# A change to a kernel

A Trainium2 kernel in raw Bass. Each change is traced through the code before it is run; then its result is given, and at the end why.

## The inputs

From the reference program:

~~~python
kernel_name = 'mk_lm_tower_d1_tok_ids256_r4_29c906'
~~~

The reference program's inputs, by name, type and shape:

~~~text
x: int32 [8, 512]
L0_tok_token_emb: float32 [8000, 64]
L0_tok_instr_emb: float32 [1024, 64]
L0_tok_arg_emb: float32 [1024, 64]
L0_tok_gamma: float32 [64]
L0_tok_beta: float32 [64]
L0_attn_Wcq: float32 [64, 96]
L0_attn_q_norm_w: float32 [96]
L0_attn_Wq_nope: float32 [96, 512]
L0_attn_Wq_rope: float32 [96, 1024]
L0_attn_Wckv: float32 [64, 32]
L0_attn_kv_norm_w: float32 [32]
L0_attn_Wk_nope: float32 [32, 512]
L0_attn_Wv: float32 [32, 512]
L0_attn_Wk_rope: float32 [64, 64]
L0_attn_W_imp: float32 [64, 1]
L0_attn_Wsel_k: float32 [64, 1536]
L0_attn_Wsel_v: float32 [64, 512]
L0_attn_Wwin_k: float32 [64, 1536]
L0_attn_Wwin_v: float32 [64, 512]
L0_attn_Wgate: float32 [64, 3]
L0_attn_Wproj: float32 [512, 64]
L0_ffn_router_w: float32 [8, 64]
L0_ffn_w1: float32 [8, 64, 64]
L0_ffn_b1: float32 [8, 64]
L0_ffn_w2: float32 [8, 64, 64]
L0_ffn_b2: float32 [8, 64]
~~~

## The kernel

This version passes the check below. Parts that the changes do not touch are left out, as marked.

~~~python
import concourse.bass as bass
from concourse import mybir
from contextlib import ExitStack
B, T, C = 8, 512, 64
P = 128
NT = T // P
TILES = B * NT
NH, NOPE, ROPE, VD = 16, 32, 64, 32
HD = NOPE + ROPE
CQ, CKV = 96, 32
KEEP = 128
QW = NOPE + ROPE + NOPE
LAT = CQ + CKV + ROPE
LATP = LAT + NOPE
NE = 8
NEXT_ID = 5
NEG = -3.0e38
PARTS = [(0, 4), (4, 6), (6, B)]
PARTS_FFN = [(0, 5), (5, B)]
PSCALE = 2.0 ** 15
K_ID, K_MASK, K_COS, K_SIN, K_IOTA, K_TRI, K_END = 0, 128, 384, 704, 1024, 1152, 1216
ARGS = ["x", "L0_tok_token_emb", "L0_tok_instr_emb", "L0_tok_arg_emb", "L0_tok_gamma", "L0_tok_beta",
# ... lines 23 to 26 left out
def tower(nc, d, out):
    fp32, bf16, fp16, i32 = mybir.dt.float32, mybir.dt.bfloat16, mybir.dt.float16, mybir.dt.int32
    ALU, ACT, AX = mybir.AluOpType, mybir.ActivationFunctionType, mybir.AxisListType
    ds = bass.ds
    ctx = ExitStack()
    with ctx:
        def sb(name, shape, dt=fp32):
            return ctx.enter_context(nc.sbuf_tensor(name, shape, dt))
        def ps(name, shape):
            return ctx.enter_context(nc.psum_tensor(name, shape, fp32))
        def sem(name):
            return ctx.enter_context(nc.semaphore(name))
        cst = sb("cst", [P, K_END])
        ident = cst[:, K_ID:K_ID + P]
# ... lines 41 to 109 left out
        kk = [sb(f"kk{i}", [P, 5, P]) for i in range(2)]
        work = big[:].rearrange("p a n -> p (a n)")
        NPR, NRT, NOB = 7 * P, 2 * 5 * ROPE, NT * 3 * VD
        pr = [work[:, i * NPR:(i + 1) * NPR] for i in range(2)]
        pT = [work[:, (2 + i) * NPR:(3 + i) * NPR].bitcast(fp16).rearrange("p (c n) -> p c n", c=2) for i in range(2)]
# ... lines 115 to 118 left out
        qT = [sb(f"qT{i}", [P, T]) for i in range(2)]
        kwT = [sb(f"kwT{i}", [P, T]) for i in range(2)]
        ksT = [sb(f"ksT{i}", [P, KEEP]) for i in range(2)]
# ... lines 122 to 137 left out
        S = [ps(f"S{i}", [P, 1024]) for i in range(2)]
        PT = ps("PT", [P, 1024])
        O = ps("O", [P, 512])
        X = ps("X", [P, 512])
        s = {n: sem(n) for n in [
            "ld_x", "ld_cst", "ld_w", "ld_wimp", "gathered0", "gathered1", "gathered2", "kconst",
            "dve_chain", "pool_chain", "act_chain", "pe_chain",
            "pos_ready", "posT", "idx_ready", "emb_summed", "var_ready", "std_ready", "xn_ready",
            "xnT_psum", "xnT_sb", "lat_psum", "lat_sb", "lat_rsqrt", "lat_done", "imp_sb", "imp_psum", "rank_ready", "rank_psum", "rank_sb",
            "gsum_psum", "gexp_in", "gexp_out", "wq_scaled", "wT_psum", "wT_sb", "wabs_psum", "wabs_sb",
            "phaseA", "zero_rows", "wrow_ready", "wbound_psum", "wv_scaled", "wqk_split", "x_low", "x_rows", "x_sel", "ones_col",
            "ld_lat", "ld_rank", "ld_xnT", "onehot_ready", "k1_moved",
            "v_psum", "v_act", "v_dve", "v_high", "v_split",
            "scores_ready", "max_ready", "probs_ready", "pT_psum", "pT_hi", "pT_sb", "pv_done", "comb_done",
            "coef_chain", "osum_part", "osum_done",
            "x_ready", "x_evac", "rope_tmp", "rope_q", "rope_k",
            "oT_psum", "oT_act", "oT_dve", "attn_psum", "h_done",
            "t2_psum", "t2_sb", "rl_psum", "rexp_in", "rexp_out", "comb_ready", "pairsel_ready", "cT_psum", "cT_sb",
            "ffn_h", "ffn_gelu", "ffn_cb", "ffn_hs", "ffn_y", "ffn_yT", "ffn_back", "ffn_out1", "ffn_out", "stored"]}
        block = ctx.enter_context(nc.Block())
        class Chain:
            def __init__(self, eng, name):
                self.eng, self.sem, self.n = eng, s[name], 0
            def link(self, ins):
                ins.then_inc(self.sem, 1)
                self.n += 1
                self.eng.wait_ge(self.sem, self.n)
        VBANK = [S[0][:, 0:512], S[0][:, 512:1024], S[1][:, 0:512], S[1][:, 512:1024]]
        TBANK = [X[0:C, :], S[0][0:C, 0:512]]
        LEAD = ["cq", "k1", "qp0", "qp1", "sel", "kp0", "kp1", "qT0", "kT0", "sT0", "qT1"]
        NX = (NH - 2) * 5 + 2 + len(LEAD)
        def x_index(p, kind):
            return 5 * p + ["sT", "kT", "qp", "kp", "qT"].index(kind)
        def x_lead(kind):
            return LEAD.index(kind) - len(LEAD)
        def xbase(b):
            return b * NX + len(LEAD)
        def kblocks(t):
            return (t + 1) * P, KEEP, (P if t == 0 else 2 * P)
        @block.sync
        def _(sp):
            def ld(dst, src, name):
                sp.dma_start(dst, src).then_inc(s[name], 16)
# ... lines 181 to 216 left out
            def load_latents(b):
                sp.dma_start(lat_b[:], lat_all[:, ds(b * NT, NT), :]).then_inc(s["ld_lat"], 16)
                sp.dma_start(xn_b[:], xn_all[:, ds(b * NT * C, NT * C)].rearrange("p (t c) -> p t c", t=NT)).then_inc(s["ld_lat"], 16)
            def load_ranks(b):
                sp.dma_start(rank_b[:], rankT[:, ds(b, 1), :].rearrange("p a t -> p (a t)")).then_inc(s["ld_rank"], 16)
            def load_rows(b):
                sp.dma_start(xnT_b[0:C], xnT_all[0:C, ds(b * T, T)]).then_inc(s["ld_xnT"], 16)
# ... lines 224 to 227 left out
            with sp.Fori(0, B - 1) as b:
                sp.wait_ge(s["x_ready"], xbase(b) + x_lead("sel") + 1)
                load_latents(b + 1)
                load_ranks(b + 1)
                sp.wait_ge(s["x_ready"], xbase(b) + x_index(NH - 3, "kp") + 1)
                load_rows(b + 1)
            out_v = out.rearrange("b (t p) c -> b p t c", p=P)
# ... lines 235 to 240 left out
        def _(g):
# ... lines 242 to 245 left out
            for i in range(2):
                g.memset(kk[i][:, :, 0:NOPE], 0.0).then_inc(s["kconst"], 1)
            g.memset(lat_all[:, :, LAT:LATP], 0.0).then_inc(s["kconst"], 1)
            for i in range(2):
# ... lines 250 to 254 left out
            for b in range(B):
                for t in range(NT):
                    for a in range(3):
                        r = (b * NT + t) * C
                        g.indirect_dma_start(
                            out=big[:, a, r:r + C], out_offset=None, in_=tables[a],
                            in_offset=bass.IndirectOffsetOnAxis(ap=idx[:, a, t, b:b + 1], axis=0),
                        ).then_inc(s[f"gathered{[b_lo <= b < b_hi for b_lo, b_hi in PARTS].index(True)}"], 16)
            kr = lat_all[:, :, CQ + CKV:LAT].rearrange("p (b t) r -> p b t r", b=B)
            hf, hb = ROPE // 2, B // 2
# ... lines 265 to 278 left out
            for lo, hi, f in ((0, CQ, st[:, 2, 0:TILES]), (CQ, P, st[:, 2, TILES:])):
                g.tensor_tensor(lat_all[:, :, lo:hi], lat_all[:, :, lo:hi],
                                f.unsqueeze(2).to_broadcast([P, TILES, hi - lo]), ALU.mult).then_inc(s["lat_done"], 1)
            def rope(src, tmp, done, tiles, base_tmp):
                v = src[:, 0:tiles, NOPE:HD]
                g.tensor_tensor(tmp[:, 0, 0:tiles, :], v, cos5[:, 0:tiles, :], ALU.mult)
                g.tensor_tensor(tmp[:, 1, 0:tiles, :], v, sin5[:, 0:tiles, :], ALU.mult).then_inc(s["rope_tmp"], 1)
                g.wait_ge(s["rope_tmp"], base_tmp)
                hf = ROPE // 2
                g.tensor_tensor(src[:, 0:tiles, NOPE:NOPE + hf], tmp[:, 0, 0:tiles, 0:hf], tmp[:, 1, 0:tiles, hf:ROPE], ALU.subtract)
                g.tensor_tensor(src[:, 0:tiles, NOPE + hf:HD], tmp[:, 0, 0:tiles, hf:ROPE], tmp[:, 1, 0:tiles, 0:hf], ALU.add).then_inc(done, 1)
            def rope_q(par, b, hh, x):
                g.wait_ge(s["x_evac"], x + 2)
                rope(qs[par], rt[0], s["rope_q"], NT, b * (2 * NH) + hh * 2 + 1)
            def rope_k(par, b, hh, x):
                g.wait_ge(s["x_evac"], x + 2)
                rope(kk[par], rt[1], s["rope_k"], 5, b * (2 * NH) + hh * 2 + 2)
            def branch_sum(par, b, hh):
                g.wait_ge(s["comb_done"], b * NH + hh + 2)
                g.wait_ge(s["osum_done"], b * NH + hh + 2)
                g.tensor_tensor(osum[:], obr[par][:, :, 0, :], obr[par][:, :, 1, :], ALU.add).then_inc(s["osum_part"], 1)
                g.wait_ge(s["osum_part"], b * NH + hh + 1)
                g.tensor_tensor(o_b[:, :, ds(hh * VD, VD)], osum[:], obr[par][:, :, 2, :], ALU.add).then_inc(s["osum_done"], 1)
            def split_values(par, b, hh):
                V = vall[:, :, ds(hh * VD, VD)]
                g.tensor_copy(vh[par][:, 0, :, 0:VD], V).then_inc(s["v_high"], 1)
                g.wait_ge(s["v_high"], b * NH + hh + 1)
                g.nop(nofuse=True)
                g.tensor_tensor(vh[par][:, 1, :, 0:VD], V, vh[par][:, 0, :, 0:VD], ALU.subtract).then_inc(s["v_split"], 1)
            def split_first(b):
                g.wait_ge(s["v_act"], b * 5 + 5)
                g.wait_ge(s["v_dve"], b * 4 + 4)
                g.nop(nofuse=True)
                split_values(0, b, 0)
            rope_q(0, 0, 0, xbase(0) + x_lead("qp0"))
            rope_k(0, 0, 0, xbase(0) + x_lead("kp0"))
            rope_q(1, 0, 1, xbase(0) + x_lead("qp1"))
            rope_k(1, 0, 1, xbase(0) + x_lead("kp1"))
            split_first(0)
            def heads(b):
                with g.Fori(0, NH // 2 - 1) as hp:
                    for par in range(2):
                        split_values(1 - par, b, hp * 2 + (par + 1))
                        rope_q(par, b, hp * 2 + (par + 2), xbase(b) + hp * 10 + x_index(par, "qp"))
                        rope_k(par, b, hp * 2 + (par + 2), xbase(b) + hp * 10 + x_index(par, "kp"))
                        branch_sum(par, b, hp * 2 + par)
            with g.Fori(0, B - 1) as b:
                heads(b)
                split_values(1, b, NH - 1)
                branch_sum(0, b, NH - 2)
                rope_q(0, b + 1, 0, xbase(b + 1) + x_lead("qp0"))
                rope_k(0, b + 1, 0, xbase(b + 1) + x_lead("kp0"))
                rope_q(1, b + 1, 1, xbase(b + 1) + x_lead("qp1"))
                branch_sum(1, b, NH - 1)
                rope_k(1, b + 1, 1, xbase(b + 1) + x_lead("kp1"))
                split_first(b + 1)
            heads(B - 1)
            split_values(1, B - 1, NH - 1)
            branch_sum(0, B - 1, NH - 2)
            branch_sum(1, B - 1, NH - 1)
        @block.scalar
        def _(act):
            def copy(dst, src):
                return nc.scalar.activation(dst, src, ACT.Copy)
            act.sem_inc(s["x_evac"], 1)
            act.sem_inc(s["probs_ready"], 2)
            k = 0
            for b_lo, b_hi in PARTS:
                n = (b_hi - b_lo) * NT
                for _i in range(2):
                    k += 1
                    act.wait_ge(s["var_ready"], k)
                    nc.scalar.activation(st[:, 1, 0:n], st[:, 0, 0:n], ACT.Sqrt).then_inc(s["std_ready"], 1)
                for b in range(b_lo, b_hi):
                    act.wait_ge(s["xnT_psum"], b + 1)
                    copy(xnT_all[0:C, b * T:(b + 1) * T], TBANK[b % 2]).then_inc(s["xnT_sb"], 1)
                for b in range(b_lo, b_hi):
                    for k2 in range(2):
                        act.wait_ge(s["lat_psum"], 2 * b + k2 + 1)
                        src = [S[1], PT][b % 2][:, 512 * k2:512 * k2 + 2 * (LAT + 3)].rearrange("p (t c) -> p t c", t=2)
                        n = b * NT + 2 * k2
                        for t in range(2):
                            row = (n + t) // NT if (n + t) // NT < 7 else 8
                            sq = vall[:, row, (n + t) % NT * P:(n + t) % NT * P + P]
                            nc.scalar.activation(sq[:, 0:CQ], src[:, t, 0:CQ], ACT.Square, accum_out=st[:, 5, n + t:n + t + 1])
                            nc.scalar.activation(sq[:, CQ:P], src[:, t, CQ:P], ACT.Square,
                                                 accum_out=st[:, 5, TILES + n + t:TILES + n + t + 1])
                        copy(gl_all[:, n:n + 2, :], src[:, :, LAT:LAT + 3])
                        copy(lat_all[:, n:n + 2, 0:LAT], src[:, :, 0:LAT]).then_inc(s["lat_sb"], 1)
            act.wait_ge(s["var_ready"], 2 * len(PARTS) + 1)
            nc.scalar.activation(st[:, 1, :], st[:, 0, :], ACT.Sqrt).then_inc(s["std_ready"], 1)
            act.wait_ge(s["gexp_in"], 1)
            nc.scalar.activation(gate_all[:], gate_all[:], ACT.Exp).then_inc(s["gexp_out"], 1)
            def evac(dst, src, x):
                act.wait_ge(s["x_ready"], x + 1)
                copy(dst, src).then_inc(s["x_evac"], 1)
            def evac_q(par, x):
                act.wait_ge(s["x_ready"], x + 1)
                nc.scalar.activation(qs[par][:], X[:, 0:512].rearrange("p (t q) -> p t q", t=NT), ACT.Copy,
                                     scale=qkinv[:, 0:1]).then_inc(s["x_evac"], 1)
            def evac_k(par, x):
                act.wait_ge(s["x_ready"], x + 1)
                nc.scalar.activation(kk[par][:, :, NOPE:P], X[:, 0:5 * HD].rearrange("p (t q) -> p t q", t=5), ACT.Copy,
                                     scale=qkinv[:, 1:2]).then_inc(s["x_evac"], 1)
            def probs(u, t, b, U):
                n1, n2, n3 = kblocks(t)
                par = u % 2
                act.wait_ge(s["max_ready"], U + 3)
                act.wait_ge(s["pT_psum"], U + 1)
                for k, (lo, n) in enumerate(((0, n1), (4 * P, n2), (5 * P, n3))):
                    last = nc.scalar.activation(pr[par][:, lo:lo + n], zs[par][:, lo:lo + n], ACT.Exp,
                                                bias=negm[par][:, k:k + 1], scale=-1.0)
                last.then_inc(s["probs_ready"], 1)
            def take_hi(u, t, U):
                par = u % 2
                n1, n2, n3 = kblocks(t)
                act.wait_ge(s["pT_psum"], U + 3)
                act.wait_ge(s["pv_done"], U + 1)
                for lo, n in ((0, n1), (4 * P, P + n3)):
                    nc.scalar.activation(pT[par][:, 0, lo:lo + n], PT[:, lo:lo + n], ACT.Copy, scale=PSCALE).then_inc(s["pT_hi"], 1)
            def turn(b, U, xb, p, last, nxt=None):
                for t in range(NT):
                    u = p * NT + t
                    if t == 0 and last < 2:
                        evac(ksT[1 - p][:], X[:, 0:KEEP], xb + x_index(0, "sT"))
                        evac(kwT[1 - p][:], X[:, 0:T], xb + x_index(0, "kT"))
                    if t == 1 and last < 1:
                        evac_q(p, xb + x_index(0, "qp"))
                    if t == 2 and last < 1:
                        evac_k(p, xb + x_index(0, "kp"))
                    if t == 3 and last < 1:
                        evac(qT[p][:], X[:, 0:T], xb + x_index(0, "qT"))
                    if nxt is not None and last in (1, 2):
                        lead(LEAD[:7], (t - 1 if last == 1 else t + 3), nxt)
                    if last < 2 or t < 3:
                        take_hi(u + 1, (t + 1) % NT, U + t + 1)
                    if nxt is not None and last == 2 and t >= 2:
                        if t == 2:
                            act.wait_ge(s["v_split"], b * NH + NH)
                        value(b + 1, (t - 2) * 2)
                    if last < 2 or t < 1:
                        probs(u + 3, (t + 3) % NT, b, U + t + 3)
            def value(b, i):
                act.wait_ge(s["v_psum"], b * 9 + i + 1)
                copy(vall[:, i, :], VBANK[i % 4]).then_inc(s["v_act"], 1)
            def lead(kinds, i, nxt):
                if not 0 <= i < len(kinds):
                    return
                kind = kinds[i]
                x = nxt + LEAD.index(kind)
                if kind == "cq":
                    evac(cqT[0:CQ, 0, :], X[0:CQ, 0:T], x)
                elif kind == "k1":
                    evac(k1n[:], X[:, 0:T], x)
                elif kind == "sel":
                    evac(selxT[0:C], X[0:C, 0:KEEP], x)
                elif kind[:2] == "qp":
                    evac_q(int(kind[2]), x)
                elif kind[:2] == "kp":
                    evac_k(int(kind[2]), x)
            def behind(b, nxt, U, first):
                def attended(c):
                    act.wait_ge(s["oT_psum"], (b - 1) * 4 + c + 1)
                    copy(oT[:, c, :], PT[:, 0:512]).then_inc(s["oT_act"], 1)
                evac(qT[0][:], X[:, 0:T], nxt + LEAD.index("qT0"))
                value(b, 4)
                evac(kwT[0][:], X[:, 0:T], nxt + LEAD.index("kT0"))
                value(b, 6)
                evac(ksT[0][:], X[:, 0:KEEP], nxt + LEAD.index("sT0"))
                value(b, 8)
                evac(qT[1][:], X[:, 0:T], nxt + LEAD.index("qT1"))
                if not first:
                    attended(0)
                probs(0, 0, b, U)
                if not first:
                    attended(2)
                probs(1, 1, b, U + 1)
                take_hi(0, 0, U)
                probs(2, 2, b, U + 2)
            for i in range(7):
                lead(LEAD, i, 0)
            value(0, 0)
            value(0, 2)
            behind(0, 0, 0, True)
            def heads(b):
                with act.Fori(0, NH // 2 - 1) as hp:
                    for p in range(2):
                        turn(b, b * (NH * NT) + hp * 8 + p * NT, xbase(b) + hp * 10 + p * 5, p, 0)
            def last_heads(b, nxt):
                for p in range(2):
                    turn(b, b * (NH * NT) + (NH - 2 + p) * NT, xbase(b) + (NH - 2 + p) * 5, p, 1 + p, nxt)
            with act.Fori(0, B - 1) as b:
                heads(b)
                nxt = xbase(b + 1) - len(LEAD)
                last_heads(b, nxt)
                behind(b + 1, nxt, (b + 1) * (NH * NT), False)
            heads(B - 1)
            last_heads(B - 1, None)
            for c in range(0, 4, 2):
                act.wait_ge(s["oT_psum"], (B - 1) * 4 + c + 1)
                copy(oT[:, c, :], PT[:, 0:512]).then_inc(s["oT_act"], 1)
            for b in range(B):
                for i, (b_lo, b_hi) in enumerate(PARTS_FFN):
                    if b == (0, 2)[i]:
                        act.wait_ge(s["var_ready"], 2 * len(PARTS) + 2 + i)
                        n = (b_hi - b_lo) * NT
                        nc.scalar.activation(st[:, 1, 0:n], st[:, 0, 0:n], ACT.Sqrt).then_inc(s["std_ready"], 1)
                act.wait_ge(s["t2_psum"], b + 1)
                copy(xnT_all[0:C, b * T:(b + 1) * T], TBANK[b % 2])
                copy(xnT_all[C:P, b * T:(b + 1) * T], TBANK[b % 2]).then_inc(s["t2_sb"], 1)
            act.wait_ge(s["rexp_in"], 1)
            nc.scalar.activation(scr[:, 0:TILES * NE], scr[:, 0:TILES * NE], ACT.Exp).then_inc(s["rexp_out"], 1)
            for b in range(B):
                act.wait_ge(s["cT_psum"], b + 1)
                copy(cT_all[:, b * T:(b + 1) * T], PT[0:3 * NE, (b % 2) * 512:(b % 2) * 512 + 512]).then_inc(s["cT_sb"], 1)
            def gelus(b):
                for c in range(4):
                    act.wait_ge(s["ffn_h"], b * 4 + c + 1)
                    act.wait_ge(s["ffn_hs"], b * 4 + c + 1)
                    nc.scalar.activation(hT[c], S[c // 2][:, (c % 2) * 512:(c % 2) * 512 + 512], ACT.Gelu,
                                         bias=b1[:, c:c + 1]).then_inc(s["ffn_gelu"], 1)
            def take_y(b, first):
                act.wait_ge(s["ffn_y"], b + 1)
                if not first:
                    act.wait_ge(s["ffn_back"], b)
                copy(yT, O[0:C, :]).then_inc(s["ffn_yT"], 1)
            gelus(0)
            gelus(1)
# ... lines 507 to 512 left out
        def _(dve):
            v = nc.vector
            ch = Chain(dve, "dve_chain")
            L = ch.link
# ... lines 517 to 587 left out
            def bc(ap, shape):
                return ap.to_broadcast(shape)
            def rsqrt(n, k):
                a, r, y, z = (st[:, i, 0:n] for i in (0, 1, 2, 3))
                dve.wait_ge(s["std_ready"], k)
                L(v.reciprocal(y, r))
                L(v.tensor_tensor(z, y, y, ALU.mult))
                L(v.tensor_tensor(z, z, a, ALU.mult))
                L(v.tensor_scalar(z, z, -0.5, 1.5, ALU.mult, ALU.add))
                L(v.tensor_tensor(y, y, z, ALU.mult))
# ... lines 598 to 621 left out
            def latent_factors():
                dve.wait_ge(s["lat_sb"], 2 * B)
                v.tensor_scalar(st[:, 0, 0:TILES], st[:, 5, 0:TILES], 1.0 / CQ, 1e-6, ALU.mult, ALU.add)
                v.tensor_scalar(st[:, 0, TILES:], st[:, 5, TILES:], 1.0 / CKV, 1e-6, ALU.mult, ALU.add).then_inc(s["var_ready"], 1)
                rsqrt(2 * TILES, 2 * len(PARTS) + 1)
                dve.sem_inc(s["lat_rsqrt"], 1)
            def gates_in():
                dve.wait_ge(s["gsum_psum"], 1)
                L(v.tensor_reduce(gate_all[:], O[:, 0:TILES * 3].rearrange("p (b t g) -> p b g t", b=B, t=NT), op=ALU.add, axis=AX.X))
                L(v.tensor_reduce(st[:, 4, 0:B], gate_all[:], op=ALU.max, axis=AX.X))
                L(v.tensor_tensor(gate_all[:], gate_all[:], bc(st[:, 4, 0:B].unsqueeze(2), [P, B, 3]), ALU.subtract))
                v.tensor_scalar(gate_all[:], gate_all[:], 1.0 / T, None, ALU.mult).then_inc(s["gexp_in"], 1)
            def gates_out():
                dve.wait_ge(s["gexp_out"], 1)
                L(v.tensor_reduce(st[:, 4, 0:B], gate_all[:], op=ALU.add, axis=AX.X))
                L(v.reciprocal(st[:, 5, 0:B], st[:, 4, 0:B]))
                L(v.tensor_scalar(st[:, 5, 0:B], st[:, 5, 0:B], vscale[:, 0:1], None, ALU.mult))
                L(v.tensor_tensor(gate_all[:], gate_all[:], bc(st[:, 5, 0:B].unsqueeze(2), [P, B, 3]), ALU.mult))
            def low_cq(x):
                dve.wait_ge(s["x_evac"], x + 2)
                v.scalar_tensor_tensor(cqT[0:CQ, 1, :], X[0:CQ, 0:T], 1.0, cqT[0:CQ, 0, :], ALU.mult, ALU.subtract).then_inc(s["x_low"], 1)
            def split_rows(b):
                dve.wait_ge(s["ld_xnT"], b * 16 + 16)
                v.tensor_copy(xh[0:C], xnT_b[0:C]).then_inc(s["x_rows"], 1)
                dve.wait_ge(s["x_rows"], b * 2 + 1)
                v.tensor_tensor(xh[C:P], xnT_b[0:C], xh[0:C], ALU.subtract).then_inc(s["x_rows"], 1)
            def split_selected(b, x):
                dve.wait_ge(s["x_evac"], x + 2)
                v.tensor_copy(selh[0:C], selxT[0:C]).then_inc(s["x_sel"], 1)
                dve.wait_ge(s["x_sel"], b * 2 + 1)
                v.tensor_tensor(selh[C:P], selxT[0:C], selh[0:C], ALU.subtract).then_inc(s["x_sel"], 1)
# ... lines 653 to 674 left out
            def maxima(u, t, U):
                par = u % 2
                n1, n2, n3 = kblocks(t)
                dve.wait_ge(s["scores_ready"], U + 1)
                dve.wait_ge(s["probs_ready"], U + 1)
                dve.nop(nofuse=True)
                for k, (lo, n, m) in enumerate(((0, n1, mask_c[:, T - n1:T]), (4 * P, n2, mask_c[:, 0:n2]),
                                                (5 * P, n3, mask_w[:, 2 * P - n3:2 * P]))):
                    z = S[par][:, lo:lo + n]
                    last = v.tensor_tensor_reduce(out=zs[par][:, lo:lo + n], in0=z, in1=m, scale=-1.0, scalar=3.0e38, op0=ALU.add, op1=ALU.min,
                                                  accum_out=negm[par][:, k:k + 1])
                last.then_inc(s["max_ready"], 1)
            def take_lo(u, t, U):
                par = u % 2
                n1, n2, n3 = kblocks(t)
                for k, (lo, n) in enumerate(((0, n1), (4 * P, P + n3))):
                    dve.wait_ge(s["pT_hi"], 2 * U + k + 1)
                    last = v.scalar_tensor_tensor(pT[par][:, 1, lo:lo + n], PT[:, lo:lo + n], PSCALE, pT[par][:, 0, lo:lo + n],
                                                  ALU.mult, ALU.subtract)
                last.then_inc(s["pT_sb"], 1)
            def combine(par, b, H):
                dve.wait_ge(s["pv_done"], H * NT + 6)
                o3 = O[:, 0:NT * 3 * (VD + 1)].rearrange("p (a d) -> p a d", d=VD + 1)
                v.reciprocal(rinv[:].rearrange("p t k -> p (t k)").unsqueeze(2), o3[:, :, VD:VD + 1]).then_inc(s["coef_chain"], 1)
                dve.wait_ge(s["coef_chain"], H * 2 + 1)
                v.tensor_tensor(coef[:], rinv[:], bc(gate_all[:, ds(b, 1), :], [P, NT, 3]), ALU.mult).then_inc(s["coef_chain"], 1)
                dve.wait_ge(s["coef_chain"], H * 2 + 2)
                dve.wait_ge(s["osum_done"], H + 1)
                v.tensor_tensor(obr[par][:].rearrange("p t k d -> p (t k) d"),
                                o3[:, :, 0:VD],
                                bc(coef[:].rearrange("p t k -> p (t k)").unsqueeze(2), [P, NT * 3, VD]),
                                ALU.mult).then_inc(s["comb_done"], 1)
            def value(b, i):
                dve.wait_ge(s["v_psum"], b * 9 + i + 1)
                v.tensor_copy(vall[:, i, :], VBANK[i % 4]).then_inc(s["v_dve"], 1)
            def turn(b, H, p, last, nxt=None):
                U = H * NT
                for t in range(NT):
                    u = p * NT + t
                    if nxt is not None and last == 1 and t == 1:
                        low_cq(nxt + LEAD.index("cq"))
                    if nxt is not None and last == 1 and t == 3:
                        split_rows(b + 1)
                    if nxt is not None and last == 2 and t == 2:
                        split_selected(b + 1, nxt + LEAD.index("sel"))
                    if last < 2 or t < 1:
                        maxima(u + 3, (t + 3) % NT, U + t + 3)
                    if last < 2 or t < 3:
                        take_lo(u + 1, (t + 1) % NT, U + t + 1)
                    if nxt is not None and last == 2 and t >= 2:
                        if t == 2:
                            dve.wait_ge(s["v_split"], H + 1)
                        value(b + 1, (t - 2) * 2 + 1)
                combine(p, b, H)
            def mark_selected(b):
                dve.wait_ge(s["ld_rank"], b * 16 + 16)
                v.tensor_tensor(onehot[:], bc(iota_row.unsqueeze(1), [P, NT, KEEP]),
                                bc(rank_b[:].unsqueeze(2), [P, NT, KEEP]), ALU.is_equal).then_inc(s["onehot_ready"], 1)
            def attended(b, c):
                dve.wait_ge(s["oT_psum"], b * 4 + c + 1)
                v.tensor_copy(oT[:, c, :], PT[:, 512:1024]).then_inc(s["oT_dve"], 1)
            def residual(b):
                dve.wait_ge(s["attn_psum"], b + 1)
                hb = h_all[:, ds(b * (NT * C), NT * C)]
                v.tensor_tensor(hb, O[:, 0:NT * C], hb, ALU.add).then_inc(s["h_done"], 1)
            def behind(b, U, first):
                dve.wait_ge(s["x_evac"], xbase(b) + x_lead("k1") + 2)
                v.tensor_copy(k1T[:], k1n[:]).then_inc(s["k1_moved"], 1)
                value(b, 5)
                value(b, 7)
                if not first:
                    attended(b - 1, 1)
                maxima(0, 0, U)
                if not first:
                    attended(b - 1, 3)
                maxima(1, 1, U + 1)
                if not first:
                    residual(b - 1)
                maxima(2, 2, U + 2)
                take_lo(0, 0, U)
# ... lines 755 to 760 left out
            def heads(b):
                with dve.Fori(0, NH // 2 - 1) as hp:
                    turn(b, b * NH + hp * 2, 0, 0)
                    turn(b, b * NH + hp * 2 + 1, 1, 0)
# ... lines 765 to 778 left out
            for i, (b_lo, b_hi) in enumerate(PARTS_FFN):
                layernorm(xn_all, h_all, 2 * len(PARTS) + 2 + i, b_lo * NT, b_hi * NT).then_inc(s["xn_ready"], 1)
            n = TILES * NE
            e3 = scr[:, 0:n].rearrange("p (n e) -> p n e", e=NE)
# ... lines 783 to 824 left out
            def expert_scale(b):
                for c in range(4):
                    dve.wait_ge(s["ffn_cb"], b * 4 + c + 1)
                    dve.wait_ge(s["ffn_gelu"], b * 4 + c + 1)
                    v.tensor_tensor(hs[c], hT[c], PT[:, (c % 2) * 512:(c % 2) * 512 + 512], ALU.mult).then_inc(s["ffn_hs"], 1)
            def finish(b, y):
                dve.wait_ge(s["ffn_back"], b + 1)
                v.tensor_tensor(y, X[:, 0:NT * C], xn_all[:, ds(b * (NT * C), NT * C)], ALU.add).then_inc(s["ffn_out1"], 1)
                dve.wait_ge(s["ffn_out1"], b + 1)
                hb = h_all[:, ds(b * (NT * C), NT * C)]
                v.tensor_tensor(hb, y, hb, ALU.add).then_inc(s["ffn_out"], 1)
# ... lines 836 to 841 left out
        def _(pe):
# ... lines 843 to 864 left out
            pe.wait_ge(s["wrow_ready"], 1)
            mm(PT[:, 0:3], ones[:], wrow[:, 7:10], start=True, stop=True).then_inc(s["wbound_psum"], 1)
            def transposes(name, sb_name, b_lo=0, b_hi=B, behind_evac=None):
                for b in range(b_lo, b_hi):
                    if b >= 2:
                        pe.wait_ge(s[sb_name], b - 1)
                    for t in range(NT):
                        n_ = (b * NT + t) * C
                        last = tp(TBANK[b % 2][:, t * P:(t + 1) * P], xn_all[:, n_:n_ + C], ident)
                    last.then_inc(s[name], 1)
                    if behind_evac is not None and b >= 1:
                        pe.wait_ge(s[sb_name], b)
                        behind_evac(b - 1)
# ... lines 878 to 898 left out
            mm(O[:, 0:TILES * 3], ones[:], gl_all[:].rearrange("p n g -> p (n g)"), start=True, stop=True).then_inc(s["gsum_psum"], 1)
            def x_wait(x):
                pe.wait_ge(s["x_evac"], x + 1)
            def q_proj(h, x):
                x_wait(x)
                pe.nop(nofuse=True)
                for t in range(NT):
                    for c, a in ((0, 0), (0, 1), (1, 0)):
                        last = mm(X[:, t * QW:(t + 1) * QW], cqT[:, c, t * P:(t + 1) * P],
                                  wqh[:, a].rearrange("c h q -> c (h q)")[:, ds(h * QW, QW)], start=(c + a == 0), stop=(c == 1))
                last.then_inc(s["x_ready"], 1)
            def k_proj(h, x):
                x_wait(x)
                pe.nop(nofuse=True)
                for t in range(NT):
                    for a in range(2):
                        mm(X[:, t * HD:(t + 1) * HD], xh[:, t * P:(t + 1) * P],
                           wkw[:, a].rearrange("c h q -> c (h q)")[:, ds(h * HD, HD)], start=(a == 0), stop=(a == 1))
                for a in range(2):
                    last = mm(X[:, NT * HD:5 * HD], selh[:], wks[:, a].rearrange("c h q -> c (h q)")[:, ds(h * HD, HD)],
                              start=(a == 0), stop=(a == 1))
                last.then_inc(s["x_ready"], 1)
            def q_turn(par, x, H):
                x_wait(x)
                pe.wait_ge(s["rope_q"], H + 1)
                for t in range(NT):
                    last = tp(X[:, t * P:(t + 1) * P], qs[par][:, t, :], ident)
                last.then_inc(s["x_ready"], 1)
            def k_turn(par, x, H):
                x_wait(x)
                pe.wait_ge(s["rope_k"], H + 1)
                for t in range(NT):
                    last = tp(X[:, t * P:(t + 1) * P], kk[par][:, t, :], ident)
                last.then_inc(s["x_ready"], 1)
            def s_turn(par, x, H):
                x_wait(x)
                pe.wait_ge(s["rope_k"], H + 1)
                tp(X[:, 0:P], kk[par][:, 4, :], ident).then_inc(s["x_ready"], 1)
            def lead(kind, b, nxt):
                x = nxt + LEAD.index(kind)
                if kind == "cq":
                    x_wait(x)
                    pe.wait_ge(s["ld_lat"], b * 32 + 32)
                    for t in range(NT):
                        last = tp(X[0:CQ, t * P:(t + 1) * P], lat_b[:, t, 0:CQ], ident)
                    last.then_inc(s["x_ready"], 1)
                elif kind == "k1":
                    x_wait(x)
                    pe.wait_ge(s["x_low"], b + 1)
                    for t in range(NT):
                        last = tp(X[:, t * P:(t + 1) * P], lat_b[:, t, CQ:LATP], ident)
                    last.then_inc(s["x_ready"], 1)
                elif kind == "sel":
                    x_wait(x)
                    pe.wait_ge(s["onehot_ready"], b + 1)
                    for t in range(NT):
                        last = mm(X[0:C, 0:KEEP], xn_b[:, t, :], onehot[:, t, :], start=(t == 0), stop=(t == NT - 1))
                    last.then_inc(s["x_ready"], 1)
                elif kind[:2] == "qp":
                    q_proj(int(kind[2]), x)
                elif kind[:2] == "kp":
                    pe.wait_ge(s["ld_xnT"], b * 16 + 16)
                    pe.wait_ge(s["x_rows"], b * 2 + 2)
                    pe.wait_ge(s["x_sel"], b * 2 + 2)
                    k_proj(int(kind[2]), x)
            def scores(u, t, par, U):
                pe.wait_ge(s["max_ready"], U + 1)
                z = S[u % 2]
                n1, n2, n3 = kblocks(t)
                q = qT[par][:, t * P:(t + 1) * P]
                mm(z[:, 0:n1], q, k1T[:, 0:n1], start=True, stop=True)
                mm(z[:, 4 * P:5 * P], q, ksT[par][:], start=True, stop=True)
                mm(z[:, 5 * P:5 * P + n3], q, kwT[par][:, (t + 1) * P - n3:(t + 1) * P], start=True, stop=True).then_inc(s["scores_ready"], 1)
            def turn_probs(u, t, U):
                pe.wait_ge(s["probs_ready"], U + 3)
                pe.wait_ge(s["pT_sb"], U + 1)
                n1, n2, n3 = kblocks(t)
                src = pr[u % 2]
                for lo in list(range(0, n1, P)) + list(range(4 * P, 5 * P + n3, P)):
                    last = tp(PT[:, lo:lo + P], src[:, lo:lo + P], ident)
                last.then_inc(s["pT_psum"], 1)
            def values(u, t, p, U, first):
                pe.wait_ge(s["pT_sb"], U + 2)
                if t == 0:
                    pe.wait_ge(s["comb_done"], first + 1)
                    pe.wait_ge(s["v_split"], first + 1)
                w = pT[u % 2]
                for k, (blocks, v0) in enumerate((([0, 1, 2, 3][:t + 1], 0), ([4], 8),
                                                  ([5] if t == 0 else [5, 6], 4 + max(t - 1, 0)))):
                    o = O[:, (t * 3 + k) * (VD + 1):(t * 3 + k + 1) * (VD + 1)]
                    parts = [(i, c, a) for i in range(len(blocks)) for c, a in ((0, 0), (0, 1), (1, 0))]
                    for j, (i, c, a) in enumerate(parts):
                        last = mm(o, w[:, c, blocks[i] * P:(blocks[i] + 1) * P],
                                  vh[p][:, a, v0 + i, :],
                                  start=(j == 0), stop=(j == len(parts) - 1))
                last.then_inc(s["pv_done"], 1)
            def turn(h, H, xb, p, last, b=None, nxt=None):
                U = H * NT
                for t in range(NT):
                    u = p * NT + t
                    if last < 2 and t == 0:
                        s_turn(1 - p, xb + x_index(0, "sT"), H + 1)
                    if last < 1 and t == 1:
                        q_proj(h + 2, xb + x_index(0, "qp"))
                    if last < 1 and t == 2:
                        k_proj(h + 2, xb + x_index(0, "kp"))
                    if last < 1 and t == 3:
                        q_turn(p, xb + x_index(0, "qT"), H + 2)
                    i = t - 1 if last == 1 else t + 3
                    if nxt is not None and 0 <= i < 7:
                        lead(LEAD[i], b, nxt)
                    if last < 2 or t < 1:
                        if t == 1:
                            pe.wait_ge(s["x_evac"], xb + x_index(0, "kT") + 2)
                        scores(u + 3, (t + 3) % NT, p if t < 1 else 1 - p, U + t + 3)
                    if last < 2 and t == 0:
                        k_turn(1 - p, xb + x_index(0, "kT"), H + 1)
                    if last < 2 or t < 3:
                        turn_probs(u + 1, (t + 1) % NT, U + t + 1)
                    if nxt is not None and last == 2 and t >= 2:
                        value(b, (t - 2) * 2)
                        value(b, (t - 2) * 2 + 1)
                    values(u, t, p, U + t, H)
            def value(b, i):
                if i >= 4 and i % 2 == 0:
                    pe.wait_ge(s["v_act"], b * 5 + (i - 4) // 2 + 1)
                if i >= 4 and i % 2 == 1:
                    pe.wait_ge(s["v_dve"], b * 4 + (i - 5) // 2 + 1)
                if i < 4:
                    lhs, rhs = k1n[:, i * P:(i + 1) * P], wv[:]
                elif i < 8:
                    lhs, rhs = xnT_b[:, (i - 4) * P:(i - 3) * P], wvw[:]
                else:
                    lhs, rhs = selxT[:], wvs[:]
                mm(VBANK[i % 4], lhs, rhs, start=True, stop=True).then_inc(s["v_psum"], 1)
            def behind(b, nxt, H, first):
                def attended(c):
                    if c >= 2:
                        pe.wait_ge(s[["oT_act", "oT_dve"][c % 2]], (b - 1) * 2 + 1)
                    for t in range(NT):
                        last = tp(PT[:, (c % 2) * 512 + t * P:(c % 2) * 512 + (t + 1) * P], o_b[:, t, c * P:(c + 1) * P], ident)
                    last.then_inc(s["oT_psum"], 1)
                q_turn(0, nxt + LEAD.index("qT0"), H)
                value(b, 4)
                value(b, 5)
                k_turn(0, nxt + LEAD.index("kT0"), H)
                value(b, 6)
                value(b, 7)
                s_turn(0, nxt + LEAD.index("sT0"), H)
                value(b, 8)
                q_turn(1, nxt + LEAD.index("qT1"), H + 1)
                if not first:
                    pe.wait_ge(s["osum_done"], H + 2)
                    pe.wait_ge(s["pT_sb"], H * NT + 1)
                    attended(0)
                    attended(1)
                pe.wait_ge(s["v_act"], b * 5 + 5)
                pe.wait_ge(s["v_dve"], b * 4 + 4)
                pe.wait_ge(s["k1_moved"], b + 1)
                pe.wait_ge(s["x_evac"], nxt + LEAD.index("sT0") + 2)
                scores(0, 0, 0, H * NT)
                if not first:
                    attended(2)
                    attended(3)
                scores(1, 1, 0, H * NT + 1)
                if not first:
                    project(b - 1, H)
                scores(2, 2, 0, H * NT + 2)
                turn_probs(0, 0, H * NT)
            def project(b, H):
                pe.wait_ge(s["comb_done"], H + 1)
                pe.wait_ge(s["oT_act"], b * 2 + 2)
                pe.wait_ge(s["oT_dve"], b * 2 + 2)
                for t in range(NT):
                    for c in range(4):
                        last = mm(O[:, t * C:(t + 1) * C], oT[:, c, t * P:(t + 1) * P], wproj[:, c, :], start=(c == 0), stop=(c == 3))
                last.then_inc(s["attn_psum"], 1)
            def heads(b):
                with pe.Fori(0, NH // 2 - 1) as hp:
                    for p in range(2):
                        turn(hp * 2 + p, b * NH + hp * 2 + p, xbase(b) + hp * 10 + p * 5, p, 0)
            pe.wait_ge(s["wqk_split"], 2)
            for kind in LEAD[:4]:
                lead(kind, 0, 0)
            pe.wait_ge(s["rank_ready"], 1)
            for t in range(NT):
                last = tp(S[0][:, t * B:(t + 1) * B], rankm[:, t * P:(t + 1) * P], cst[0:B, 0:B])
            last.then_inc(s["rank_psum"], 1)
            for kind in LEAD[4:7]:
                lead(kind, 0, 0)
            pe.wait_ge(s["wv_scaled"], 3)
            pe.wait_ge(s["ones_col"], 4)
            for i in range(4):
                value(0, i)
            behind(0, 0, 0, True)
            with pe.Fori(0, B - 1) as b:
                heads(b)
                nxt = xbase(b + 1) - len(LEAD)
                for p in range(2):
                    turn(NH - 2 + p, b * NH + (NH - 2 + p), xbase(b) + (NH - 2 + p) * 5, p, 1 + p, b + 1, nxt)
                behind(b + 1, nxt, (b + 1) * NH, False)
                pe.wait_ge(s["h_done"], b + 1)
            heads(B - 1)
            for p in range(2):
                turn(NH - 2 + p, B * NH - 2 + p, xbase(B - 1) + (NH - 2 + p) * 5, p, 1 + p)
            pe.wait_ge(s["osum_done"], B * NH + 2)
            pe.wait_ge(s["pT_sb"], B * NH * NT + 1)
            for c in range(4):
                if c >= 2:
                    pe.wait_ge(s[["oT_act", "oT_dve"][c % 2]], (B - 1) * 2 + 1)
                for t in range(NT):
                    last = tp(PT[:, (c % 2) * 512 + t * P:(c % 2) * 512 + (t + 1) * P], o_b[:, t, c * P:(c + 1) * P], ident)
                last.then_inc(s["oT_psum"], 1)
            project(B - 1, B * NH)
            pe.wait_ge(s["h_done"], B)
            pe.wait_ge(s["x_evac"], xbase(B) - len(LEAD) + 1)
            def router(b):
                for n_ in range(b * NT, b * NT + NT):
                    last = mm(PT[:, n_ * NE:(n_ + 1) * NE], xnT_all[:, n_ * P:(n_ + 1) * P], rwT[:], start=True, stop=True)
                last.then_inc(s["rl_psum"], 1)
            for i, (b_lo, b_hi) in enumerate(PARTS_FFN):
                pe.wait_ge(s["xn_ready"], len(PARTS) + 1 + i)
                transposes("t2_psum", "t2_sb", b_lo, b_hi, router)
            pe.wait_ge(s["t2_sb"], B)
            router(B - 1)
            def hidden(b, waits=True, between=None):
                for c in range(4):
                    if waits:
                        pe.wait_ge(s["ffn_gelu"], b * 4 + (c - 3))
                        pe.nop(nofuse=True)
                    half = slice((c % 2) * C, (c % 2) * C + C)
                    mm(S[c // 2][:, (c % 2) * 512:(c % 2) * 512 + 512], w1[half, c // 2].rearrange("i e o -> i (e o)"),
                       xnT_all[half, b * T:(b + 1) * T], start=True, stop=True).then_inc(s["ffn_h"], 1)
                    if c == 1 and between is not None:
                        between()
            def weights(b, c):
                pe.wait_ge(s["ffn_hs"], b * 4 + c + 3)
                pe.nop(nofuse=True)
                mm(PT[:, (c % 2) * 512:(c % 2) * 512 + 512], pairsel[:, c, :], cT_all[:, ds(b * T, T)],
                   start=True, stop=True).then_inc(s["ffn_cb"], 1)
            def outputs(b, first, more=True):
                if not first:
                    pe.wait_ge(s["ffn_yT"], b)
# ... lines 1142 to 1144 left out
                for c in range(4):
# ... lines 1146 to 1149 left out
                    if more:
                        weights(b + 1, c)
            def back(b, first=False):
                pe.wait_ge(s["ffn_yT"], b + 1)
                if not first:
                    pe.wait_ge(s["ffn_out1"], b)
                pe.nop(nofuse=True)
                for t in range(NT):
                    last = tp(X[:, t * C:(t + 1) * C], yT[:, t * P:(t + 1) * P], cst[0:C, 0:C])
                last.then_inc(s["ffn_back"], 1)
# ... lines 1160 to 1182 left out
N_W = 33
def _constants():
# ... lines 1185 to 1198 left out
    pos = np.tile(np.arange(T, dtype=np.float32), (B, 1))
# ... lines 1200 to 1203 left out
def kernel(**inputs):
# ... lines 1205 to 1214 left out
    for name, a in given.items():
        arrays[f"in_{name}_dram"] = a
        aps[name] = nc.dram_tensor(f"in_{name}_dram", a.shape, _mybir.dt.from_np(a.dtype), kind="ExternalInput").ap()
    out = nc.dram_tensor("out_0_dram", (B, T, C), _mybir.dt.float32, kind="ExternalOutput").ap()
# ... lines 1219 to 1222 left out
~~~

## The check

Each version is built for the chip and then run in the instruction-level simulator with its race detector on. The run must end, and the outputs must be finite and agree with the reference within bounds. A version can fail by a data race, a semaphore race, a deadlock, NaN or inf, wrong values, a read of memory that it has not written, or a refusal by the build. The simulator fills memory that was never written with NaN and refuses most reads of bytes that still belong to an earlier tile.

## Change 1, to the kernel above

~~~diff
--- before.py
+++ after.py
@@ -163,11 +163,12 @@
                 self.n += 1
                 self.eng.wait_ge(self.sem, self.n)
         VBANK = [S[0][:, 0:512], S[0][:, 512:1024], S[1][:, 0:512], S[1][:, 512:1024]]
+        ZT = PT[:, 7 * P:8 * P]
         TBANK = [X[0:C, :], S[0][0:C, 0:512]]
         LEAD = ["cq", "k1", "qp0", "qp1", "sel", "kp0", "kp1", "qT0", "kT0", "sT0", "qT1"]
-        NX = (NH - 2) * 5 + 2 + len(LEAD)
+        NX = (NH - 2) * 4 + 1 + len(LEAD)
         def x_index(p, kind):
-            return 5 * p + ["sT", "kT", "qp", "kp", "qT"].index(kind)
+            return 4 * p + ["kT", "qp", "kp", "qT"].index(kind)
         def x_lead(kind):
             return LEAD.index(kind) - len(LEAD)
         def xbase(b):
@@ -319,8 +320,8 @@
                 with g.Fori(0, NH // 2 - 1) as hp:
                     for par in range(2):
                         split_values(1 - par, b, hp * 2 + (par + 1))
-                        rope_q(par, b, hp * 2 + (par + 2), xbase(b) + hp * 10 + x_index(par, "qp"))
-                        rope_k(par, b, hp * 2 + (par + 2), xbase(b) + hp * 10 + x_index(par, "kp"))
+                        rope_q(par, b, hp * 2 + (par + 2), xbase(b) + hp * 8 + x_index(par, "qp"))
+                        rope_k(par, b, hp * 2 + (par + 2), xbase(b) + hp * 8 + x_index(par, "kp"))
                         branch_sum(par, b, hp * 2 + par)
             with g.Fori(0, B - 1) as b:
                 heads(b)
@@ -389,18 +390,20 @@
                     last = nc.scalar.activation(pr[par][:, lo:lo + n], zs[par][:, lo:lo + n], ACT.Exp,
                                                 bias=negm[par][:, k:k + 1], scale=-1.0)
                 last.then_inc(s["probs_ready"], 1)
-            def take_hi(u, t, U):
+            def take_hi(u, t, U, keys=None):
                 par = u % 2
                 n1, n2, n3 = kblocks(t)
                 act.wait_ge(s["pT_psum"], U + 3)
                 act.wait_ge(s["pv_done"], U + 1)
                 for lo, n in ((0, n1), (4 * P, P + n3)):
-                    nc.scalar.activation(pT[par][:, 0, lo:lo + n], PT[:, lo:lo + n], ACT.Copy, scale=PSCALE).then_inc(s["pT_hi"], 1)
+                    last = nc.scalar.activation(pT[par][:, 0, lo:lo + n], PT[:, lo:lo + n], ACT.Copy, scale=PSCALE)
+                    if lo > 0 and keys is not None:
+                        last = copy(keys, ZT)
+                    last.then_inc(s["pT_hi"], 1)
             def turn(b, U, xb, p, last, nxt=None):
                 for t in range(NT):
                     u = p * NT + t
                     if t == 0 and last < 2:
-                        evac(ksT[1 - p][:], X[:, 0:KEEP], xb + x_index(0, "sT"))
                         evac(kwT[1 - p][:], X[:, 0:T], xb + x_index(0, "kT"))
                     if t == 1 and last < 1:
                         evac_q(p, xb + x_index(0, "qp"))
@@ -411,7 +414,7 @@
                     if nxt is not None and last in (1, 2):
                         lead(LEAD[:7], (t - 1 if last == 1 else t + 3), nxt)
                     if last < 2 or t < 3:
-                        take_hi(u + 1, (t + 1) % NT, U + t + 1)
+                        take_hi(u + 1, (t + 1) % NT, U + t + 1, ksT[1 - p][:] if t == 0 and last < 2 else None)
                     if nxt is not None and last == 2 and t >= 2:
                         if t == 2:
                             act.wait_ge(s["v_split"], b * NH + NH)
@@ -463,10 +466,10 @@
             def heads(b):
                 with act.Fori(0, NH // 2 - 1) as hp:
                     for p in range(2):
-                        turn(b, b * (NH * NT) + hp * 8 + p * NT, xbase(b) + hp * 10 + p * 5, p, 0)
+                        turn(b, b * (NH * NT) + hp * 8 + p * NT, xbase(b) + hp * 8 + p * 4, p, 0)
             def last_heads(b, nxt):
                 for p in range(2):
-                    turn(b, b * (NH * NT) + (NH - 2 + p) * NT, xbase(b) + (NH - 2 + p) * 5, p, 1 + p, nxt)
+                    turn(b, b * (NH * NT) + (NH - 2 + p) * NT, xbase(b) + (NH - 2 + p) * 4, p, 1 + p, nxt)
             with act.Fori(0, B - 1) as b:
                 heads(b)
                 nxt = xbase(b + 1) - len(LEAD)
@@ -969,11 +972,13 @@
                 mm(z[:, 0:n1], q, k1T[:, 0:n1], start=True, stop=True)
                 mm(z[:, 4 * P:5 * P], q, ksT[par][:], start=True, stop=True)
                 mm(z[:, 5 * P:5 * P + n3], q, kwT[par][:, (t + 1) * P - n3:(t + 1) * P], start=True, stop=True).then_inc(s["scores_ready"], 1)
-            def turn_probs(u, t, U):
+            def turn_probs(u, t, U, keys=None):
                 pe.wait_ge(s["probs_ready"], U + 3)
                 pe.wait_ge(s["pT_sb"], U + 1)
                 n1, n2, n3 = kblocks(t)
                 src = pr[u % 2]
+                if keys is not None:
+                    tp(ZT, kk[keys][:, 4, :], ident)
                 for lo in list(range(0, n1, P)) + list(range(4 * P, 5 * P + n3, P)):
                     last = tp(PT[:, lo:lo + P], src[:, lo:lo + P], ident)
                 last.then_inc(s["pT_psum"], 1)
@@ -997,7 +1002,7 @@
                 for t in range(NT):
                     u = p * NT + t
                     if last < 2 and t == 0:
-                        s_turn(1 - p, xb + x_index(0, "sT"), H + 1)
+                        k_turn(1 - p, xb + x_index(0, "kT"), H + 1)
                     if last < 1 and t == 1:
                         q_proj(h + 2, xb + x_index(0, "qp"))
                     if last < 1 and t == 2:
@@ -1010,11 +1015,10 @@
                     if last < 2 or t < 1:
                         if t == 1:
                             pe.wait_ge(s["x_evac"], xb + x_index(0, "kT") + 2)
+                            pe.wait_ge(s["pT_hi"], 2 * U + 4)
                         scores(u + 3, (t + 3) % NT, p if t < 1 else 1 - p, U + t + 3)
-                    if last < 2 and t == 0:
-                        k_turn(1 - p, xb + x_index(0, "kT"), H + 1)
                     if last < 2 or t < 3:
-                        turn_probs(u + 1, (t + 1) % NT, U + t + 1)
+                        turn_probs(u + 1, (t + 1) % NT, U + t + 1, 1 - p if t == 0 and last < 2 else None)
                     if nxt is not None and last == 2 and t >= 2:
                         value(b, (t - 2) * 2)
                         value(b, (t - 2) * 2 + 1)
@@ -1076,7 +1080,7 @@
             def heads(b):
                 with pe.Fori(0, NH // 2 - 1) as hp:
                     for p in range(2):
-                        turn(hp * 2 + p, b * NH + hp * 2 + p, xbase(b) + hp * 10 + p * 5, p, 0)
+                        turn(hp * 2 + p, b * NH + hp * 2 + p, xbase(b) + hp * 8 + p * 4, p, 0)
             pe.wait_ge(s["wqk_split"], 2)
             for kind in LEAD[:4]:
                 lead(kind, 0, 0)
@@ -1095,12 +1099,12 @@
                 heads(b)
                 nxt = xbase(b + 1) - len(LEAD)
                 for p in range(2):
-                    turn(NH - 2 + p, b * NH + (NH - 2 + p), xbase(b) + (NH - 2 + p) * 5, p, 1 + p, b + 1, nxt)
+                    turn(NH - 2 + p, b * NH + (NH - 2 + p), xbase(b) + (NH - 2 + p) * 4, p, 1 + p, b + 1, nxt)
                 behind(b + 1, nxt, (b + 1) * NH, False)
                 pe.wait_ge(s["h_done"], b + 1)
             heads(B - 1)
             for p in range(2):
-                turn(NH - 2 + p, B * NH - 2 + p, xbase(B - 1) + (NH - 2 + p) * 5, p, 1 + p)
+                turn(NH - 2 + p, B * NH - 2 + p, xbase(B - 1) + (NH - 2 + p) * 4, p, 1 + p)
             pe.wait_ge(s["osum_done"], B * NH + 2)
             pe.wait_ge(s["pT_sb"], B * NH * NT + 1)
             for c in range(4):
~~~

### Trace

1. The hunks, in the diff's order.
- `ZT = PT[:, 7 * P:8 * P]`: columns 896..1023 of PT, in its second bank.
- `NX` and `x_index`: four X items per turn, `sT` dropped.
- Pool `heads`: stride `hp * 8`.
- `take_hi`: optional `keys`, a ScalarE copy ZT -> ksT before the second `pT_hi` increment.
- Scalar `turn`: ksT evac from X removed; keys passed at t = 0, last < 2.
- Scalar `heads`/`last_heads`: strides 8 and 4.
- `turn_probs`: optional transpose of `kk[keys][:, 4, :]` into ZT.
- PE `turn`: `k_turn` takes the place of `s_turn` and leaves its old one after `scores`; new wait `pT_hi >= 2*U+4` at t = 1; keys passed at t = 0.
- PE `heads`, the two tail loops: strides 8 and 4.

2. Do the X counts agree? NX = 14*4 + 1 + 11 = 68. Turns 0..13 each make kT, qp, kp, qT, which is 56. Turn 14 (last = 1) makes kT, item 56, and turn 15 makes none. The total is 57, plus 11 lead items. `nxt = xbase(b+1) - 11 = xbase(b) + 57` is the first free number, as required. Turn 13 uses 52..55, with hp = 6, p = 1 giving 6*8 + 4 = 52. In `last_heads`, (NH-2)*4 = 56 for turn 14. ScalarE and PE take the items in the same order: kT at t=0, qp at 1, kp at 2, qT at 3. The final PE wait is `xbase(B) - len(LEAD) + 1` = 8*68 + 1 = 545, and evacs plus the initial `sem_inc` give 544 + 1. Exact.

3. Other users of these numbers. Pool's `rope_q` waits `x + 2` with x = xbase + hp*8 + 4*par + 1, which is the evac of qp of that turn. `rope_k` uses +2, kp. The sync queue's `load_rows` wait is x_index(13,"kp")+1 = 55 past xbase, reachable since 57 exist, and it still names turn 13's k_proj. Every remaining printed use of `"sT"` was in the two deleted lines; `sT0` is a LEAD name. The DVE waits use `xbase` and `LEAD.index`. Closed.

4. Is ZT free of other data? `turn_probs` writes 0..n1 (at most 512) and 512..5P+n3, at most 7P = 896. ZT starts at 896, and PT is 1024 wide. `take_hi`/`take_lo` read 4P for P+n3, up to 896. `attended` uses PT[:, 512:1024], but only in `behind` or the tail, after turn 15. The last ZT use is turn 14, t = 0, and PE has waited for its copy at t = 1. `lat_psum`, router and `cT` uses are outside the head phase. Closed.

5. Baselines of the pipeline counts. `turn_probs(g)` waits `pT_sb >= g+1` while `values(g)` waits g+2, so `take_lo(g)` raises it to g+2. `take_hi(g)` waits `pT_psum >= g+3`, matching `turn_probs(g)` with a base of 2. `pv_done >= g+1` names values(g-2), agreeing with `combine`'s H*4+6 after four units. `take_lo` waits 2g+1 and 2g+2 on `pT_hi`, so its base is 0, and `take_hi(g)` ends at 2g+2. The keyed unit is g = U+1, giving 2U+4: exactly the new wait. With keys the number of increments stays two, because `last` is rebound and incremented once.

6. Does the second `pT_hi` cover the scaled activation whose own increment went away? The Trainium skill gives the ScalarE queue as strict FIFO. The DVE then reads `pT[par][:, 0, 512:]`, written one instruction before the incremented copy. Is that issue order only? The read-after-write warning there concerns VectorE/ScalarE consumers issued back to back; here the increment is attached to a later engine instruction of the same kind, which fires at its completion, and it reaches that completion after the earlier one leaves the in-order pipe. `probs` likewise signals three activations through the last. The copy itself reads PSUM and not the activation's output. Closed.

7. Bank conflicts on PT's second bank. PE's ZT transpose follows `wait_ge(pT_sb, U+2)`, that is, `take_lo(U)` is complete, and that followed both `pT_hi` of unit U. So neither reader is in the bank. ScalarE's copy follows `pT_psum >= U+4`; the ZT transpose precedes the incremented one, and the skill says matmuls complete in program order. The DVE touches bank two only after `pT_hi >= 2U+4`, which now is the copy's completion; its first half reads bank one. The next PE write to PT, `turn_probs(U+2)`, waits `pT_sb >= U+3`, behind that. Closed.

8. Do `first_mm` flags damage data? They clear bits and not data, and every PT block here is a lone transpose that never accumulates. Four blocks in the bank behave like the three before. Closed.

9. ksT. Write after read: in turn H the copy writes ksT[1-p]. Head H-1 last read it in `scores` at turn H-1, t = 0. The copy waits for a transpose issued later on PE, so the read is over. Read after write: the first `scores` with par 1-p is at t = 1, behind `pT_hi >= 2U+4`. t = 2, 3 and the next turn's t = 0 follow on PE. Turn 14 has last = 1 and takes the same wait for head 15. Head 0 of a batch still uses the lead `s_turn`, with its own `x_evac` wait. First trip: H = 0, keys 1, ksT[1] filled before unit 4's scores. Closed.

10. kk. `tp(ZT, kk[1-p][:, 4, :])` follows `k_turn` in the same turn, whose `rope_k >= H+2` covers the rope of head H+1. Through turn 12 the next writer of kk[1-p] is `evac_k` in turn H+1, t = 2, waiting for a `k_proj` issued later on PE. For kk[0] after turn 13 it is lead kp0 and for kk[1] after turn 14 lead kp1, later still. Closed.

11. kwT moved earlier: evac into kwT[1-p] may now run before `scores(U+3)`, but that reads kwT[p]. The last read of kwT[1-p] was at turn H-1, t = 0. Closed. X: `q_proj` waits for kT's evac.

12. Deadlock from the new wait? PE at t = 1 needs `take_hi(U+1)`. That needs `turn_probs(U+1)` (issued at t = 0), values(U-1) (previous turn, or base 2 at U = 0) and the kT evac ahead of it, fed by `k_turn` at t = 0. `turn_probs(U+1)` needs `probs(U+1)`, issued on ScalarE a turn earlier or in `behind`, and `take_lo(U)`. DVE's `maxima(U+3)` before `take_lo(U+1)` needs scores(U+3), issued at t = 0, and `probs_ready >= U+4`. `k_turn` waits on the same rope count and on the same previous evac as the removed `s_turn`. No cycle.

13. Legality: shapes [128,128] fp32 throughout, and ScalarE may read PSUM. `keys is not None` handles keys = 0. ksT gets the same unscaled copy, so values are unchanged.

14. The riskiest new access is `scores` at t = 1 reading ksT[1-p]; `pe.wait_ge(s["pT_hi"], 2 * U + 4)` closes it. No fault stands, so a pass is the forecast; the residue is in unprinted lines such as the initial counts.

Verdict before the run: it passes the check (chance of passing: 92 in 100).

### Result

The version passed the check. It also gave the right result on a Trainium2 chip.

## Why change 1 passed

A near version failed with a data race:

~~~text
PsumBankConflict: PSUM bank conflict (core 0): Activation READ(PT) and the earlier PE WRITE(PT) both use PSUM bank 5, partitions 0-31, and nothing orders them: the earlier instruction is PE instruction #193 and engine Activation is only synchronized with PE instructions through #192.
Prior Instruction I-3465 :  PE Matmult wait:S[rope_k]>=R[PE_tmp_3461] out=[dt.float32@PT_set+896:[[1024, 128], [1, 128]]] in=[dt.float32@cst_set:[[1216, 128], [1, 128]], dt.float32@kk1_set+512:[[640, 128], [1, 128]]] start_tensor_calc=True stop_tensor_calc=True is_transpose=True tile_size=(128, 128) tile_position=(0, 0)  update:S[s_ready]++1
[cut]
~~~

From that version to this one (the hunks that bear on the fault; 12 others are left out):

~~~diff
--- before.py
+++ after.py
@@ -375,7 +374,4 @@
                 act.wait_ge(s["x_ready"], x + 1)
                 copy(dst, src).then_inc(s["x_evac"], 1)
-            def evac_s(par, H):
-                act.wait_ge(s["s_ready"], H + 1)
-                copy(ksT[par][:], ZT).then_inc(s["s_evac"], 1)
             def evac_q(par, x):
                 act.wait_ge(s["x_ready"], x + 1)
@@ -938,8 +934,8 @@
                     last = tp(X[:, t * P:(t + 1) * P], kk[par][:, t, :], ident)
                 last.then_inc(s["x_ready"], 1)
-            def s_turn(par, H):
-                pe.wait_ge(s["s_evac"], H + 1)
+            def s_turn(par, x, H):
+                x_wait(x)
                 pe.wait_ge(s["rope_k"], H + 1)
-                tp(ZT, kk[par][:, 4, :], ident).then_inc(s["s_ready"], 1)
+                tp(X[:, 0:P], kk[par][:, 4, :], ident).then_inc(s["x_ready"], 1)
             def lead(kind, b, nxt):
                 x = nxt + LEAD.index(kind)
@@ -977,9 +973,11 @@
                 mm(z[:, 4 * P:5 * P], q, ksT[par][:], start=True, stop=True)
                 mm(z[:, 5 * P:5 * P + n3], q, kwT[par][:, (t + 1) * P - n3:(t + 1) * P], start=True, stop=True).then_inc(s["scores_ready"], 1)
-            def turn_probs(u, t, U):
+            def turn_probs(u, t, U, keys=None):
                 pe.wait_ge(s["probs_ready"], U + 3)
                 pe.wait_ge(s["pT_sb"], U + 1)
                 n1, n2, n3 = kblocks(t)
                 src = pr[u % 2]
+                if keys is not None:
+                    tp(ZT, kk[keys][:, 4, :], ident)
                 for lo in list(range(0, n1, P)) + list(range(4 * P, 5 * P + n3, P)):
                     last = tp(PT[:, lo:lo + P], src[:, lo:lo + P], ident)
@@ -1005,5 +1003,5 @@
                     u = p * NT + t
                     if last < 2 and t == 0:
-                        s_turn(1 - p, H + 1)
+                        k_turn(1 - p, xb + x_index(0, "kT"), H + 1)
                     if last < 1 and t == 1:
                         q_proj(h + 2, xb + x_index(0, "qp"))
@@ -1018,9 +1016,8 @@
                         if t == 1:
                             pe.wait_ge(s["x_evac"], xb + x_index(0, "kT") + 2)
+                            pe.wait_ge(s["pT_hi"], 2 * U + 4)
                         scores(u + 3, (t + 3) % NT, p if t < 1 else 1 - p, U + t + 3)
-                    if last < 2 and t == 0:
-                        k_turn(1 - p, xb + x_index(0, "kT"), H + 1)
                     if last < 2 or t < 3:
-                        turn_probs(u + 1, (t + 1) % NT, U + t + 1)
+                        turn_probs(u + 1, (t + 1) % NT, U + t + 1, 1 - p if t == 0 and last < 2 else None)
                     if nxt is not None and last == 2 and t >= 2:
                         value(b, (t - 2) * 2)
~~~

The weakest place is the new PE write of `ZT`. It shares PT's second bank with columns 512..895, which `take_hi` and `take_lo` read. The transpose now sits in `turn_probs(u + 1, ...)`, behind `pe.wait_ge(s["pT_sb"], U + 1)`. Called with U+1, that demands U+2, so `take_lo(U)` is finished, and it had waited for both `pT_hi` increments of unit U. Both readers have left the bank.

The near version issued `tp(ZT, kk[par][:, 4, :], ident)` in `s_turn` at t = 0, behind only `s_evac` and `rope_k`. The message shows that instruction (I-3465, `PT_set+896`, `kk1_set+512`, updating `s_ready`) as PE #193, with Activation synchronized only through #192. `evac_s` waited on `s_ready`, so the unordered read is likely the second-half activation of `take_hi` for the unit just turned. #192 is likely that unit's last transpose.

On the other side, the ScalarE copy of ZT runs behind `pT_psum`, and `pe.wait_ge(s["pT_hi"], 2 * U + 4)` orders `ksT` before its scores.

The message names the shared PSUM bank and partitions 0-31, and the skill page gives the rule: two engines may not be in one PSUM bank and quadrant at once, even at different columns. The page adds that such reads mostly return wrong data on trn2. The near version on a chip: not run.

The trace in hindsight. The forecast was right. Step 7 decided it: the ZT transpose follows `wait_ge(pT_sb, U+2)`, which puts both readers of unit U out of the bank. That is exactly the protection whose lack the near version's message reports. Steps 5 and 12 rest on starting counts partly in left-out lines (2 for `pT_psum` and `pv_done`, 1 for `pT_sb`). The simulator pass fits those counts. Step 6 rests on ScalarE's in-order queue to let one increment cover the scaled activation before it. The race detector accepted this and the chip run gave the right result, which shows no failure there but proves no general rule.

To carry over. When a transpose is moved into spare columns of a PSUM bank that other engines read, check that its wait covers the last reader of the whole bank, not just the last reader of those columns.
